# A change to a kernel

A Trainium2 kernel in raw Bass. Each change is traced through the code before it is run; then its result is given, and at the end why.

## The inputs

From the reference program:

~~~python
kernel_name = 'mk_adaln_ffn_d2_seqx_r8_5d3135'
~~~

The reference program's inputs, by name, type and shape:

~~~text
x: float32 [128, 32, 512]
cond_128: float32 [128, 128]
fside_S_0: float32 [32]
L0_cond_W0: float32 [128, 128]
L0_cond_b0: float32 [128]
L0_cond_W1: float32 [128, 128]
L0_cond_b1: float32 [128]
L0_cond_W2: float32 [128, 8]
L0_cond_b2: float32 [8]
L0_cond_weight: float32 [8, 32, 32, 1]
L0_cond_bias_k: float32 [8, 32]
L0_ffn_W_base: float32 [512, 512]
L0_ffn_b_base: float32 [512]
L0_ffn_enc0: float32 [32, 512]
L0_ffn_enc1: float32 [8, 512]
L0_ffn_coefs0: float32 [3, 512, 32]
L0_ffn_coefs1: float32 [3, 512, 8]
L0_ffn_mask0: bool [3, 512, 32]
L0_ffn_mask1: bool [3, 512, 8]
L1_cond_weight: float32 [32, 8, 9]
L1_cond_c_weight: float32 [32, 128]
L1_ffn_w1: float32 [1376, 512]
L1_ffn_w2: float32 [512, 1376]
L1_ffn_w3: float32 [1376, 512]
~~~

## The kernel

This version passes the check below. Parts that the changes do not touch are left out, as marked.

~~~python
import concourse.bass as bass
from concourse import mybir
from contextlib import ExitStack
FP32 = mybir.dt.float32
BF16 = mybir.dt.bfloat16
FP32R = mybir.dt.float32r
ALU = mybir.AluOpType
ACT = mybir.ActivationFunctionType
AX = mybir.AxisListType
P = 128
BATCH, CH, H = 128, 32, 512
PH = 4
Q = H // PH
TB = P // CH
TILES = BATCH // TB
KATT = 8
EXPERTS = 3
RANK = 40
GROUPS, TAPS = 4, 9
GC = CH // GROUPS
SLOTS = TAPS + 2 * (PH - 1)
HID = 1376
HK = (HID + P - 1) // P
HL = HID - (HK - 1) * P
CHUNKS = [(0, 464), (464, 464), (928, 448)]
NC = len(CHUNKS)
CW = 464
EGROUPS = [(0, 4), (4, 8), (8, HK)]
COND_OPS = 3 * P + KATT + CH + 2
COND_ROWS = H + CH + KATT
EPS = 1e-5
MAGIC = 12582912.0
U1 = 4
WEFF_BANKS = (2, 3, 6, 4)
WPARTS = (HK + 1) // 2
LOAD_STEPS = 1
STAGE0 = 21
def build(nc, x, cond_ops, cond_rows, expert_ops, wbT, enc, coefs, masks, fT, convw, fw1, fw3, fw2, out):
    ctx = ExitStack()
    with ctx:
        def sb(name, shape, dt):
            return ctx.enter_context(nc.sbuf_tensor(name, shape, dt))
        def sem(name):
            return ctx.enter_context(nc.semaphore(name))
        x1_all = sb("x1_all", [P, TILES, H], FP32)
        zq_all = sb("zq_all", [P, TILES, PH, P], BF16)
        up_q = [sb(f"up_q{n}", [P, PH, HID], BF16) for n in range(2)]
        down_q = sb("down_q", [P, HK, H], BF16)
        step = sb("step", [P, TILES], FP32)
        ident = sb("ident", [P, P], FP32)
        identb = sb("identb", [P, P], BF16)
        wsum = sb("wsum", [P, 3, WPARTS], FP32)
        wtot = sb("wtot", [P, 3, WPARTS], FP32)
        wmean = sb("wmean", [P, 3], FP32)
        whalf = sb("whalf", [P, 3], FP32)
        REGION = 9664
        region = sb("region", [P, REGION], FP32)
        used = [0]
        def cut(n):
            used[0] += n
            assert used[0] <= REGION, used[0]
            return region[:, used[0] - n:used[0]]
        mixw = cut(TILES * P).rearrange("p (t c) -> p t c", t=TILES)
        neg = cut(HID // 2).bitcast(BF16)
        xs = cut(U1 * H).rearrange("p (s r q) -> p s r q", s=U1, r=PH)
        rows3 = cut(TILES * P // 2).bitcast(BF16)
        zb0 = cut(TB * Q)
        zqn = cut(TB * Q // 2).bitcast(BF16).rearrange("p (b q) -> p b q", b=TB)
        used[0] = 0
        gate = cut(2 * HID).rearrange("p (s n) -> p s n", s=2)
        g = cut(2 * HID).rearrange("p (s n) -> p s n", s=2)
        gmag = cut(HID)
        gq = cut(HID).bitcast(BF16).rearrange("p (s n) -> p s n", s=2)
        hT = cut(HK * P).bitcast(BF16).rearrange("p (s k c) -> p s k c", s=2, k=HK)
        weff = [sb(f"weff{n}", [P, PH, H], FP32R) for n in range(2)]
        yT = [sb(f"yT{n}", [P, PH, P], FP32R) for n in range(2)]
        toep = [sb(f"toep{n}", [P, SLOTS, CH], FP32R) for n in range(2)]
        x1s = [sb(f"x1s{n}", [P, TB, Q + 2], FP32R) for n in range(2)]
        x1p = [sb(f"x1p{s}", [P, TB, Q + 2], FP32) for s in range(2)]
        ctxb = sb("ctxb", [P, BATCH], FP32)
        zb1 = sb("zb1", [P, TB * Q], FP32)
        zb = [b.rearrange("p (b q) -> p b q", b=TB) for b in (zb0, zb1[:])]
        zs = sb("zs", [P, TB, Q], FP32)
        zmax = sb("zmax", [P, TB], FP32)
        mraw = sb("mraw", [TB, CH], FP32)
        step1 = sb("step1", [TB, CH], FP32)
        scale = sb("scale", [TB, PH, CH], FP32)
        scale1 = sb("scale1", [TB, CH], FP32)
        stepd = sb("stepd", [TB, TB, CH], FP32)
        ones4 = sb("ones4", [TB, 1], FP32)
        ft_sb = x1_all[:, 0:4, :]
        wb_sb = x1_all[:, 4:8, :]
        cf_sb = x1_all[:, 9, 0:EXPERTS * PH * RANK].rearrange("p (e n) -> p e n", e=EXPERTS)
        mcf = x1_all[:, 8, 0:EXPERTS * PH * RANK].rearrange("p (e n) -> p e n", e=EXPERTS)
        cfs = x1_all[:, 10, 0:2 * PH * RANK].rearrange("p (a n) -> p a n", a=2)
        mk_sb = x1_all[:, 15, H // 2:H // 2 + EXPERTS * PH * RANK // 4].bitcast(mybir.dt.uint8).rearrange("p (e n) -> p e n", e=EXPERTS)
        co_sb = x1_all[:, 12, 0:COND_OPS]
        cond_sb, w0_sb, w1c_sb = (co_sb[:, n * P:(n + 1) * P] for n in range(3))
        w2c_sb = co_sb[:, 3 * P:3 * P + KATT]
        cw_sb = co_sb[:, 3 * P + KATT:3 * P + KATT + CH]
        b0_sb = co_sb[:, COND_OPS - 2:COND_OPS - 1]
        b1_sb = co_sb[:, COND_OPS - 1:COND_OPS]
# ... lines 103 to 110 left out
        cr_sb = x1_all[0:1, 17:19, :].rearrange("p a n -> p (a n)")[:, 0:COND_ROWS]
        bb_sb, fs_sb, b2_sb = cr_sb[:, 0:H], cr_sb[:, H:H + CH], cr_sb[:, H + CH:COND_ROWS]
        enc_sb = x1_all[0:RANK, 14, :]
        g_sb = x1_all[0:RANK, 11, :]
        attT = x1_all[0:KATT, 16, 0:BATCH]
        eo_sb = zq_all[0:KATT, 8:13, :, :].rearrange("p t r c -> p (t r c)").bitcast(FP32)[:, 0:CH * CH + CH]
        kw_sb = eo_sb[:, 0:CH * CH]
        bk_sb = eo_sb[:, CH * CH:CH * CH + CH]
        cbv = x1_all[:, 16, 192:256]
        cbr = x1_all[:, 16, 256:320].rearrange("p (a n) -> p a n", a=2)
        ctxr = x1_all[:, 16, 320:448].rearrange("p (r c) -> p r c", r=PH)
        cbs = x1_all[:, 16, 448:496].bitcast(BF16).rearrange("p (k n) -> p k n", k=3)
        toep_raw = zs[:].rearrange("p b q -> p (b q)")[:, 0:SLOTS * CH].rearrange("p (s c) -> p s c", s=SLOTS)
        bbr = x1_all[0:1, 19:20, :]
        bbs = x1_all[0:1, 20, :].bitcast(BF16)[:, 0:H]
        bbs2 = x1_all[0:1, 20, :].bitcast(BF16)[:, H:2 * H]
        bbs3 = x1_all[0:1, 15, :].bitcast(BF16)
        bb3 = sb("bb3", [P, H], BF16)
        sel = sb("sel", [P, P], BF16)
        stage = x1_all[:, STAGE0:TILES, :].rearrange("p t n -> p (t n)")[:, 0:PH * HID]
        stage2 = x1_all[:, STAGE0:TILES, :].rearrange("p t n -> p (t n)")[:, 0:HK * H]
        ps = ctx.enter_context(nc.psum_tensor("ps", [P, 8, 512], FP32))
        zqT = ps[:, 7, 0:TB * P // 2].bitcast(BF16)
        gT = ps[:, 4:7, 0:4 * P // 2].bitcast(BF16)
        ld_cond = sem("ld_cond")
# ... lines 136 to 160 left out
        x_loaded = [sem(f"x_loaded{s}") for s in range(U1)]
        shuffled = [sem(f"shuffled{s}") for s in range(2)]
        yhigh_done = sem("yhigh_done")
        yT_mm, yT_ev = sem("yT_mm"), sem("yT_ev")
        x1_mm, x1_done = sem("x1_mm"), sem("x1_done")
        xhigh_done, xlow_done = sem("xhigh_done"), sem("xlow_done")
        z_mm, zb_done, zmax_done, zmaxT_mm = sem("z_mm"), sem("zb_done"), sem("zmax_done"), sem("zmaxT_mm")
        mixw_zeroed = sem("mixw_zeroed")
        mraw_done, step_done, scale_done = sem("mraw_done"), sem("step_done"), sem("scale_done")
        srep_mm, zs_done, zqn_done = sem("srep_mm"), sem("zs_done"), sem("zqn_done")
        scale1_done = sem("scale1_done")
        zqT_mm, zq_done = sem("zqT_mm"), sem("zq_done")
        steps_kept = sem("steps_kept")
        gpart_done = sem("gpart_done")
        rowdeq_done = sem("rowdeq_done")
        up_mm, gate_done, g_done = sem("up_mm"), sem("gate_done"), sem("g_done")
        gmax_done, gstep_done, gscale_done, gdeq_done = sem("gmax_done"), sem("gstep_done"), sem("gscale_done"), sem("gdeq_done")
        gmag_done, gq_done, hT_mm, hT_done = sem("gmag_done"), sem("gq_done"), sem("hT_mm"), sem("hT_done")
        down_mm, y_done, stored = sem("down_mm"), sem("y_done"), sem("stored")
        rowdeq = sb("rowdeq", [P, 2, 2], FP32)
        gmax = sb("gmax", [P, NC], FP32)
        gst = sb("gst", [P, 2, 4], FP32)
        def weight_parts(w):
            if w < 2:
                return [(P, stage[:, r * HID:(r + 1) * HID], up_q[w][:, r, :], HID) for r in range(PH)]
            parts = [(P, stage2[:, 2 * c * H:2 * (c + 1) * H],
                      down_q[:, 2 * c:2 * c + 2, :].rearrange("p k n -> p (k n)"), 2 * H)
                     for c in range((HK - 1) // 2)]
            return parts + [(HL, stage2[0:HL, (HK - 1) * H:HK * H], down_q[0:HL, HK - 1, :], H)]
        def mix_copy(copy, oq, j):
            src = ps[CH * oq:CH * oq + CH, 0:2, :].rearrange("p k n -> p (k n)").rearrange(
                "p (g t j) -> p g t j", t=TILES, j=TB)[:, :, :, j]
            dst = mixw[CH * j:CH * j + CH, :, j * CH + oq:(j + 1) * CH:4].rearrange("p t g -> p g t")
            return copy(dst, src)
        block = ctx.enter_context(nc.Block())
        @block.sync
        def _(sp):
            sp.dma_start(co_sb, cond_ops).then_inc(ld_cond, 16)
            sp.dma_start(cr_sb, cond_rows).then_inc(ld_rows1, 16)
            sp.dma_start(eo_sb, expert_ops).then_inc(ld_exp, 16)
            sp.dma_start(cf_sb, coefs).then_inc(ld_coef, 16)
            sp.dma_start(mk_sb, masks).then_inc(ld_coef, 16)
            sp.dma_start(xs[:, 0], x[0]).then_inc(x_loaded[0], 16)
            sp.dma_start(ft_sb, fT).then_inc(ld_fold, 16)
            sp.dma_start(enc_sb, enc).then_inc(ld_fold, 16)
            sp.dma_start(wb_sb, wbT).then_inc(ld_wb, 16)
            for t in range(1, U1):
                sp.dma_start(xs[:, t], x[t]).then_inc(x_loaded[t], 16)
            sp.wait_ge(zeroed, 1)
            sp.wait_ge(cb_done, 1)
            for k in range(3):
                sp.dma_start(rows3[k:k + 1, :].rearrange("p (b o) -> p b o", b=BATCH), cbs[:, k, :]).then_inc(ld_rows, 16)
            sp.wait_ge(bb_done, 1)
            for k, part in enumerate((bbs, bbs2, bbs3[:, 0:H])):
                sp.dma_start(bb3[k:k + 1, :], part).then_inc(ld_rows, 16)
            for r in range(PH):
                for gr in range(GROUPS):
                    p0 = gr * GC * PH + r
                    sp.dma_start(toep_raw[p0:p0 + (GC - 1) * PH + 1:PH, PH - 1 + r:PH - 1 + r + TAPS, gr * GC:(gr + 1) * GC],
                                 convw[gr]).then_inc(ld_conv, 16)
            def shuffle(k, u):
                d = 2 + u
                s, tile = d % 2, 4 * k + d
                sp.wait_ge(x1_done, tile + 1)
                for b in range(TB):
                    sp.dma_start(x1p[s][:, b, 1:Q + 1],
                                 x1_all[b * CH:(b + 1) * CH, tile, :]).then_inc(shuffled[s], 16)
                if not (isinstance(k, int) and tile + U1 >= TILES):
                    sp.dma_start(xs[:, d % U1], x[tile + U1]).then_inc(x_loaded[d % U1], 16)
            shuffle(0, -2)
            shuffle(0, -1)
            with sp.Fori(0, 6) as k:
                for u in range(U1):
                    shuffle(k, u)
            for u in range(6):
                shuffle(6, u)
            with sp.Fori(0, TILES) as t:
                sp.wait_ge(y_done, t + 1)
                sp.dma_start(out[t], x1_all[:, t, :]).then_inc(stored, 16)
            sp.wait_ge(stored, 16 * TILES)
        @block.gpsimd
        def _(pool):
            n = [0]
            def link(ins):
                n[0] += 1
                ins.then_inc(pool0, 1)
                pool.wait_ge(pool0, n[0])
            nc.gpsimd.memset(ones1, 1.0)
            link(nc.gpsimd.memset(ident[:], 0.0))
            link(nc.gpsimd.affine_select(out=ident[:], in_=ident[:], compare_op=ALU.not_equal, fill=1.0,
                                         base=0, pattern=[[-1, P]], channel_multiplier=1))
            nc.gpsimd.nop().then_inc(consts, 1)
            nc.gpsimd.memset(bb3[:], 0.0)
            nc.gpsimd.memset(rows3.bitcast(FP32), 0.0)
            nc.gpsimd.memset(toep_raw, 0.0)
            nc.gpsimd.memset(ones4[:], 1.0)
            link(nc.gpsimd.memset(sel[:], 0.0))
            nc.gpsimd.memset(sel[0:3, :], 1.0)
            nc.gpsimd.tensor_copy(identb[:], ident[:])
            nc.gpsimd.memset(x1p[0][:], 0.0)
            nc.gpsimd.memset(x1p[1][:], 0.0)
            link(nc.gpsimd.memset(wsum[:], 0.0))
            nc.gpsimd.nop().then_inc(zeroed, 1)
            for r in (2, 3):
                pool.wait_ge(weff_high, r + 1)
                nc.gpsimd.tensor_tensor(weff[1][:, r, :], wb_sb[:, r, :], weff[0][:, r, :].bitcast(FP32),
                                        ALU.subtract).then_inc(weff_ev_pool, 1)
            for w in range(3):
                parts = weight_parts(w)
                pool.wait_ge(w_abs, PH * w + len(parts))
                link(nc.gpsimd.partition_all_reduce(wtot[:, w, :], wsum[:, w, :], P, bass.bass_isa.ReduceOp.add))
                for i in range(1, len(parts)):
                    link(nc.gpsimd.tensor_tensor(wtot[:, w, 0:1], wtot[:, w, 0:1], wtot[:, w, i:i + 1], ALU.add))
                link(nc.gpsimd.tensor_scalar(wmean[:, w:w + 1], wtot[:, w, 0:1], 1.0 / (H * HID), EPS,
                                             ALU.mult, ALU.max))
                link(nc.gpsimd.tensor_scalar(whalf[:, w:w + 1], wmean[:, w:w + 1], -0.5, None, ALU.mult))
                nc.gpsimd.nop().then_inc(w_half, 1)
                for i, (rows, src, dst, width) in enumerate(parts):
                    link(nc.gpsimd.tensor_scalar(neg[0:rows, 0:width], src, whalf[0:rows, w:w + 1], None, ALU.is_lt))
                    pool.wait_ge(w_above, PH * w + i + 1)
                    link(nc.gpsimd.tensor_tensor(dst, dst, neg[0:rows, 0:width], ALU.subtract))
                    nc.gpsimd.nop().then_inc(w_free, 1)
        @block.scalar
        def _(act):
            def raw_parts(w):
                src = (fw1, fw3, fw2)[w]
                if w < 2:
                    return [(stage[:, r * HID:(r + 1) * HID], src[:, r, :], r + 1) for r in range(PH)]
                parts = [(stage2[:, k * H:(k + 2) * H].rearrange("p (k n) -> p k n", n=H),
                          src[k * P:(k + 2) * P, :].rearrange("(k p) n -> p k n", p=P),
                          min(PH, -(-(k + 2) * H // HID))) for k in range(0, HK - 1, 2)]
                return parts + [(stage2[0:HL, (HK - 1) * H:HK * H], src[(HK - 1) * P:HID, :], PH)]
            def weight_load(w, done):
                if w and done:
                    act.wait_ge(w_free, PH * (w - 1) + done)
                for dst, raw, needs in raw_parts(w):
                    if needs == done or w == 0:
                        act.dma_start(dst, raw).then_inc(ld_w, 16)
            def weight_sum(w, parts):
                act.wait_ge(ld_w, 16 * (PH * w + len(weight_parts(w))))
                for i in parts:
                    rows, src, dst, width = weight_parts(w)[i]
                    nc.scalar.activation(dst, src, ACT.Abs, accum_out=wsum[0:rows, w, i:i + 1]).then_inc(w_abs, 1)
            def weight_sign(w, i):
                rows, src, dst, width = weight_parts(w)[i]
                if i == 0:
                    act.wait_ge(w_half, w + 1)
                nc.scalar.activation(dst, src, ACT.Sign, bias=whalf[0:rows, w:w + 1]).then_inc(w_sign, 1)
            def weight_above(w, i):
                dst = weight_parts(w)[i][2]
                act.wait_ge(w_sign, PH * w + i + 1)
                nc.scalar.activation(dst, dst, ACT.Relu).then_inc(w_above, 1)
                if w < 2 and i:
                    weight_load(w + 1, i)
            act.wait_ge(ld_cond, 16)
            act.wait_ge(h1_mm, 1)
            nc.scalar.activation(h1_sb, ps[:, 6, 0:BATCH], ACT.Gelu, bias=b0_sb).then_inc(h1_act, 1)
            act.wait_ge(h2_mm, 1)
            nc.scalar.activation(h2_sb, ps[:, 6, 128:256], ACT.Gelu, bias=b1_sb).then_inc(h2_act, 1)
            act.wait_ge(nmax_done, 1)
            nc.scalar.activation(e_sb, ps[:, 7, 0:KATT], ACT.Exp, bias=nmax, accum_out=esum).then_inc(exp_act, 1)
            act.wait_ge(mixw_zeroed, 1)
            act.wait_ge(aggw_mm, 1)
            for oq in (2, 3):
                for j in range(TB):
                    mix_copy(nc.scalar.copy, oq, j).then_inc(mix_ev, 1)
            act.wait_ge(ld_rows, 16 * 6)
            act.wait_ge(zeroed, 1)
            weight_load(0, 0)
            for r in range(PH):
                act.wait_ge(weff_sum, r + 1)
                nc.scalar.copy(weff[0][:, r, :], wb_sb[:, r, :]).then_inc(weff_high, 1)
            act.wait_ge(ld_conv, 16 * PH * GROUPS)
            nc.scalar.copy(toep[0][:], toep_raw).then_inc(toep_high, 1)
            weight_sum(0, range(2))
            def add_bias(k, d):
                t = 4 * k + d
                act.wait_ge(z_mm, t + 1)
                if not (isinstance(k, int) and t < 2):
                    act.wait_ge(zs_done, t - 1)
                nc.scalar.nop()
                for b in range(TB):
                    ins = nc.scalar.activation(zb[d % 2][:, b, :], ps[:, 4 + d % 2, b * Q:(b + 1) * Q],
                                               ACT.Identity, bias=ctxb[:, bass.ds(TB * t + b, 1)])
                ins.then_inc(zb_done, 1)
            def split_x1(k, d):
                t = 4 * k + d
                act.wait_ge(shuffled[d % 2], 16 * TB * (2 * k + d // 2 + 1))
                nc.scalar.copy(x1s[0][:].rearrange("p b q -> p (b q)"),
                               x1p[d % 2][:].rearrange("p b q -> p (b q)")).then_inc(xhigh_done, 1)
            def keep_zq(k, d):
                t = 4 * k + d
                act.wait_ge(zqT_mm, t + 1)
                nc.scalar.nop()
                nc.scalar.copy(zq_all[:, t].rearrange("p r (b c) -> p r b c", b=TB),
                               zqT.rearrange("p (b r c) -> p r b c", b=TB, r=PH)).then_inc(zq_done, 1)
            def act_step1(k, d, bias=True, split=True, keep=True, between=None, after=None):
                if bias:
                    add_bias(k, d - 2)
                if between:
                    between[0](*between[1:])
                if split:
                    split_x1(k, d - 1)
                if keep:
                    keep_zq(k, d - 4)
                if after:
                    after[0](*after[1:])
# ... lines 368 to 380 left out
            act_step1(0, 1, bias=False, keep=False, after=(weight_sum, 0, range(2, PH)))
            act.wait_ge(ctxb_ev, 1)
            for t in range(2, TILES - 1):
                act_step1(0, t, keep=t > 3, between=between.get(t), after=after.get(t))
            def silu(k, u, c):
                t = 2 * k + u
                c0, width = CHUNKS[c]
                bank = 2 * ((NC * u + c) % 2)
                act.wait_ge(up_mm, NC * t + c + 1)
                if c == 0:
                    act.wait_ge(rowdeq_done, t + 1)
                nc.scalar.activation(gate[:, u, c0:c0 + width], ps[:, bank, 0:width], ACT.Silu,
                                     scale=rowdeq[:, u, 0:1]).then_inc(gate_done, 1)
            act_step1(7, 3)
            silu(0, 0, 0)
# ... lines 396 to 399 left out
            def evacuate(k, u):
                t = 2 * k + u
                s = u % 2
                for e, (k0, k1) in enumerate(EGROUPS):
                    act.wait_ge(hT_mm, NC * t + e + 1)
                    if e == 0 and not (isinstance(k, int) and t < 2):
                        act.wait_ge(down_mm, t - 1)
                    rows = [(P, k0, k1)] if k1 < HK else [(P, k0, k1 - 1), (HL, k1 - 1, k1)]
                    for p, a, b in rows:
                        ins = nc.scalar.copy(hT[0:p, s, a:b, :].rearrange("p k c -> p (k c)"),
                                             gT[0:p, e, (a - k0) * P:(b - k0) * P])
                    ins.then_inc(hT_done, 1)
            def act_step(k, u):
                silu(k, u, 0)
                silu(k, u, 1)
                evacuate(*((k, 0) if u else (k - 1, 1)))
                silu(k, u, 2)
# ... lines 417 to 422 left out
        def _(dve):
            n = [0]
            def link(ins):
                n[0] += 1
                ins.then_inc(dve0, 1)
                dve.wait_ge(dve0, n[0])
            V = nc.vector
            def evac_y(k, d):
                t = 4 * k + d
                high, low = (part[:].rearrange("p r c -> p (r c)") for part in yT)
                dve.wait_ge(yT_mm, t + 1)
                V.tensor_copy(high, ps[:, d % 2, :]).then_inc(yhigh_done, 1)
                dve.wait_ge(yhigh_done, t + 1)
                V.tensor_tensor(low, ps[:, d % 2, :], high.bitcast(FP32), ALU.subtract).then_inc(yT_ev, 1)
# ... lines 437 to 439 left out
            link(V.tensor_tensor(cfs[:, 1, :], mcf[:, 0, :], mcf[:, 1, :], ALU.add))
            V.tensor_tensor(cfs[:, 0, :], cfs[:, 1, :], mcf[:, 2, :], ALU.add).then_inc(cfs_done, 1)
            dve.wait_ge(logit_mm, 1)
            V.tensor_reduce(nmax, ps[:, 7, 0:KATT], AX.X, ALU.max, negate=True).then_inc(nmax_done, 1)
            dve.wait_ge(exp_act, 1)
            link(V.reciprocal(einv, esum))
            V.tensor_scalar(att, e_sb, einv, None, ALU.mult).then_inc(att_done, 1)
            dve.wait_ge(attT_mm, 1)
            V.tensor_copy(attT, ps[0:KATT, 7, 128:256]).then_inc(attT_done, 1)
# ... lines 449 to 456 left out
            V.tensor_copy(ctxr, cbv[:, CH:2 * CH].rearrange("p (one c) -> p one c", one=1)
                          .to_broadcast([P, PH, CH])).then_inc(ctxr_done, 1)
            dve.wait_ge(ld_rows1, 16)
            link(V.tensor_copy(bbs, bb_sb))
            link(V.tensor_tensor(bbr[:, 0, :], bb_sb, bbs, ALU.subtract))
            link(V.tensor_copy(bbs2, bbr[:, 0, :]))
            link(V.tensor_tensor(bbr[:, 0, :], bbr[:, 0, :], bbs2, ALU.subtract))
            V.tensor_copy(bbs3[:, 0:H], bbr[:, 0, :]).then_inc(bb_done, 1)
            dve.wait_ge(g_mm, 1)
# ... lines 466 to 472 left out
            for r in range(PH):
                dve.wait_ge(weff_mm, r + 1)
                V.tensor_tensor(wb_sb[:, r, :], ps[:, WEFF_BANKS[r], :], wb_sb[:, r, :], ALU.add).then_inc(weff_sum, 1)
            for r in range(2):
                dve.wait_ge(weff_high, r + 1)
                V.tensor_tensor(weff[1][:, r, :], wb_sb[:, r, :], weff[0][:, r, :].bitcast(FP32),
                                ALU.subtract).then_inc(weff_ev, 1)
            evac_y(0, 0)
            dve.wait_ge(ld_rows, 16 * 6)
            def absmax_z(k, d):
                t = 4 * k + d
                dve.wait_ge(zb_done, t + 1)
                V.tensor_reduce(zmax[:], zb[d % 2], AX.X, ALU.max, apply_absolute_value=True).then_inc(zmax_done, 1)
            def row_scale(k, d):
                t = 4 * k + d
                dve.wait_ge(zmaxT_mm, t + 1)
                V.tensor_reduce(mraw[:], ps[0:TB, 6, 0:P].rearrange("p (r c) -> p c r", r=PH), AX.X,
                                ALU.max).then_inc(mraw_done, 1)
                dve.wait_ge(mraw_done, t + 1)
                V.tensor_scalar(step1[:], mraw[:], EPS, 1.0 / 127.0, ALU.max, ALU.mult).then_inc(step_done, 1)
                dve.wait_ge(step_done, t + 1)
                V.tensor_tensor(stepd[:], step1[:].rearrange("p (one c) -> p one c", one=1).to_broadcast([TB, TB, CH]),
                                ident[0:TB, 0:TB].rearrange("p (b one) -> p b one", one=1)
                                .to_broadcast([TB, TB, CH]), ALU.mult)
                V.reciprocal(scale1[:], step1[:]).then_inc(scale1_done, 1)
                dve.wait_ge(scale1_done, t + 1)
                V.tensor_copy(scale[:], scale1[:].rearrange("p (one c) -> p one c", one=1)
                              .to_broadcast([TB, PH, CH])).then_inc(scale_done, 1)
            def low_x1(k, d):
                t = 4 * k + d
                dve.wait_ge(xhigh_done, t + 1)
                V.tensor_tensor(x1s[1][:], x1p[d % 2][:], x1s[0][:].bitcast(FP32), ALU.subtract).then_inc(xlow_done, 1)
            def add_residual(k, d):
                t = 4 * k + d
                dve.wait_ge(x1_mm, t + 1)
                V.tensor_tensor(x1_all[:, t, :], ps[:, 2 + d % 2, :],
                                xs[:, d % U1].rearrange("p r q -> p (r q)"), ALU.add).then_inc(x1_done, 1)
            def quantise_z(k, d):
                t = 4 * k + d
                dve.wait_ge(srep_mm, t + 1)
                V.tensor_tensor(zs[:], zb[d % 2], ps[:, 6, P:P + TB].rearrange("p (b one) -> p b one", one=1)
                                .to_broadcast([P, TB, Q]), ALU.mult).then_inc(zs_done, 1)
                V.tensor_copy(step[:, bass.ds(t, 1)], ps[:, 6, P + TB:P + TB + 1]).then_inc(steps_kept, 1)
                dve.wait_ge(zs_done, t + 1)
                if not (isinstance(k, int) and t < 1):
                    dve.wait_ge(zqT_mm, t)
                V.tensor_scalar(zqn.rearrange("p b q -> p (b q)"), zs[:].rearrange("p b q -> p (b q)"),
                                MAGIC, MAGIC, ALU.add, ALU.subtract).then_inc(zqn_done, 1)
            def dve_step(k, d, b=True, a=True, c=True, q=True, z=True):
                if q:
                    absmax_z(k, d - 2)
                if b:
                    add_residual(k, d)
                if c:
                    low_x1(k, d - 1)
                if a:
                    evac_y(k, d + 1)
                if z:
                    quantise_z(k, d - 3)
                if q:
                    row_scale(k, d - 2)
            dve_step(0, 0, c=False, q=False, z=False)
            dve.wait_ge(toep_high, 1)
            V.tensor_tensor(toep[1][:], toep_raw, toep[0][:].bitcast(FP32), ALU.subtract)
            dve.wait_ge(ctxb_mm, 1)
            V.tensor_copy(ctxb[:], ps[:, 5, 128:256]).then_inc(ctxb_ev, 1)
# ... lines 539 to 548 left out
            def row_factors(k, u):
                t = 2 * k + u
                V.tensor_scalar(rowdeq[:, u, :], wmean[:, 0:2], step[:, bass.ds(t, 1)], None,
                                ALU.mult).then_inc(rowdeq_done, 1)
            def gated(k, u, c):
                t = 2 * k + u
                c0, width = CHUNKS[c]
                bank = 2 * ((NC * u + c) % 2) + 1
                if c == 0:
                    dve.wait_ge(rowdeq_done, t + 1)
                dve.wait_ge(gate_done, NC * t + c + 1)
                if c == 0 and not (isinstance(k, int) and t < 2):
                    dve.wait_ge(gq_done, t - 1)
                V.scalar_tensor_tensor(g[:, u, c0:c0 + width], ps[:, bank, 0:width], rowdeq[:, u, 1:2],
                                       gate[:, u, c0:c0 + width], ALU.mult, ALU.mult).then_inc(g_done, 1)
                dve.wait_ge(g_done, NC * t + c + 1)
                V.tensor_reduce(gmax[:, c:c + 1], g[:, u, c0:c0 + width], AX.X, ALU.max,
                                apply_absolute_value=True).then_inc(gpart_done, 1)
            def quantise_g(k, u, last=False):
                t = 2 * k + u
                dve.wait_ge(gpart_done, NC * (t + 1))
                V.tensor_reduce(gst[:, u, 0:1], gmax[:], AX.X, ALU.max).then_inc(gmax_done, 1)
                dve.wait_ge(gmax_done, t + 1)
                V.tensor_scalar(gst[:, u, 1:2], gst[:, u, 0:1], EPS, 1.0 / 127.0, ALU.max, ALU.mult).then_inc(gstep_done, 1)
                dve.wait_ge(gstep_done, t + 1)
                V.reciprocal(gst[:, u, 2:3], gst[:, u, 1:2]).then_inc(gscale_done, 1)
                dve.wait_ge(gscale_done, t + 1)
                if not (isinstance(k, int) and t < 2):
                    dve.wait_ge(hT_mm, NC * (t - 1))
                if last:
                    for e, (k0, k1) in enumerate(EGROUPS):
                        cols = slice(k0 * P, min(k1 * P, HID))
                        V.tensor_scalar(gmag[:, cols], g[:, u, cols], gst[:, u, 2:3], MAGIC, ALU.mult,
                                        ALU.add).then_inc(gmag_done, 1)
                        dve.wait_ge(gmag_done, t + e + 1)
                        V.tensor_scalar(gq[:, u, cols], gmag[:, cols], MAGIC, None, ALU.subtract).then_inc(gq_done, 1)
                else:
                    V.tensor_scalar(gmag, g[:, u, :], gst[:, u, 2:3], MAGIC, ALU.mult, ALU.add).then_inc(gmag_done, 1)
                    dve.wait_ge(gmag_done, t + 1)
                    V.tensor_scalar(gq[:, u, :], gmag, MAGIC, None, ALU.subtract).then_inc(gq_done, 1)
                V.tensor_scalar(gst[:, u, 3:4], gst[:, u, 1:2], wmean[:, 2:3], None, ALU.mult).then_inc(gdeq_done, 1)
            def finish(k, u):
                t = 2 * k + u
                dve.wait_ge(down_mm, t + 1)
                dve.wait_ge(gdeq_done, t + 1)
                V.scalar_tensor_tensor(x1_all[:, t, :], ps[:, 7, :], gst[:, u, 3:4], x1_all[:, t, :],
                                       ALU.mult, ALU.add).then_inc(y_done, 1)
            def dve_step2(k, u, last=False):
                for c in range(NC):
                    gated(k, u, c)
                if not last:
                    row_factors(*((k + 1, 0) if u else (k, 1)))
                quantise_g(k, u, last)
                finish(*((k, 0) if u else (k - 1, 1)))
            dve.wait_ge(w_free, 2 * PH + WPARTS)
            dve.wait_ge(steps_kept, TILES - 4)
            row_factors(0, 0)
            dve_step(7, 3, a=False)
            dve_step(7, 4, b=False, a=False)
            row_factors(0, 1)
            gated(0, 0, 0)
            gated(0, 0, 1)
            absmax_z(7, 3)
            quantise_z(7, 2)
            gated(0, 0, 2)
            row_scale(7, 3)
            quantise_z(7, 3)
            dve.wait_ge(steps_kept, TILES)
            quantise_g(0, 0)
            dve_step2(0, 1)
            with dve.Fori(1, TILES // 2 - 1) as k:
                dve_step2(k, 0)
                dve_step2(k, 1)
            dve_step2(TILES // 2 - 1, 0)
            dve_step2(TILES // 2 - 1, 1, last=True)
            finish(TILES // 2 - 1, 1)
        @block.tensor
        def _(pe):
            mm = nc.tensor.matmul
            pe.wait_ge(ld_cond, 16)
            mm(ps[:, 6, 0:BATCH], w0_sb, cond_sb, start=True, stop=True).then_inc(h1_mm, 1)
            pe.wait_ge(consts, 1)
            pe.wait_ge(ld_rows1, 16)
            mm(ps[:, 5, CH:2 * CH], cond_sb, cw_sb, start=True, stop=False)
            mm(ps[:, 5, CH:2 * CH], ones1, fs_sb, start=False, stop=True).then_inc(ctx_mm, 1)
            pe.wait_ge(h1_act, 1)
            mm(ps[:, 6, 128:256], w1c_sb, h1_sb, start=True, stop=True).then_inc(h2_mm, 1)
            pe.wait_ge(h2_act, 1)
            mm(ps[:, 7, 0:KATT], h2_sb, w2c_sb, start=True, stop=False)
            mm(ps[:, 7, 0:KATT], ones1, b2_sb, start=False, stop=True).then_inc(logit_mm, 1)
            pe.wait_ge(att_done, 1)
            nc.tensor.transpose(ps[0:KATT, 7, 128:256], att, ident[:]).then_inc(attT_mm, 1)
            pe.wait_ge(attT_done, 1)
            pe.wait_ge(ld_exp, 16)
            mm(ps[:, 5, 0:CH], attT, bk_sb, start=True, stop=True).then_inc(aggb_mm, 1)
            pe.wait_ge(cfs_done, 1)
            pe.wait_ge(ld_fold, 32)
# ... lines 646 to 653 left out
            pe.wait_ge(ctxr_done, 1)
            nc.tensor.transpose(ps[:, 5, 128:256], ctxr.rearrange("p r c -> p (r c)"), ident[:]).then_inc(ctxb_mm, 1)
            pe.wait_ge(g_ev, 1)
            for r in range(PH):
                mm(ps[:, WEFF_BANKS[r], :], enc_sb[:, r * Q:(r + 1) * Q], g_sb, start=True, stop=True).then_inc(weff_mm, 1)
            pe.wait_ge(mix_ev, 16)
            pe.wait_ge(ld_rows, 16 * 6)
            def mix(k, d):
                t = 4 * k + d
                o = ps[:, d % 2, :]
                pe.wait_ge(x_loaded[d % U1], 16 * (k + d // U1 + 1))
                if not (isinstance(k, int) and t < 2):
                    pe.wait_ge(yT_ev, t - 1)
                rows = rows3[:, bass.ds(t * P, P)].rearrange("p (one c) -> p one c", one=1).to_broadcast([P, PH, P])
                mm(o, sel[:], rows, start=True, stop=False)
                for r in range(PH):
                    last = mm(o[:, r * P:(r + 1) * P], xs[:, d % U1, r, :], mixw[:, t, :],
                              start=False, stop=(r == PH - 1))
                last.then_inc(yT_mm, 1)
            def ffn0(k, d):
                t = 4 * k + d
                o = ps[:, 2 + d % 2, :]
                pe.wait_ge(yT_ev, t + 1)
                if not (isinstance(k, int) and t < 2):
                    pe.wait_ge(x1_done, t - 1)
                mm(o, sel[:], bb3[:], start=True, stop=False)
                for r in range(PH):
                    if isinstance(k, int) and t == 0:
                        pe.wait_ge(*((weff_ev, r + 1) if r < 2 else (weff_ev_pool, r - 1)))
                    for n, (yn, wn) in enumerate(((0, 0), (0, 1), (1, 0))):
                        last = mm(o, yT[yn][:, r, :], weff[wn][:, r, :],
                                  start=False, stop=(r == PH - 1 and n == 2))
                last.then_inc(x1_mm, 1)
            def conv(k, d):
                t = 4 * k + d
                pe.wait_ge(xlow_done, t + 1)
                for dq in (-1, 0, 1):
                    s0 = 2 * PH - 1 - PH * dq
                    for n, (wn, xn) in enumerate(((0, 0), (0, 1), (1, 0))):
                        last = mm(ps[:, 4 + d % 2, :], toep[wn][:, s0:s0 + PH, :].rearrange("p r c -> p (r c)"),
                                  x1s[xn][:, :, 1 + dq:1 + dq + Q], start=(dq == -1 and n == 0), stop=(dq == 1 and n == 2))
                last.then_inc(z_mm, 1)
            def transpose_q(k, d):
                t = 4 * k + d
                pe.wait_ge(zqn_done, t + 1)
                if not (isinstance(k, int) and t < 1):
                    pe.wait_ge(zq_done, t)
                for b in range(TB):
                    last = nc.tensor.transpose(zqT[:, b * P:(b + 1) * P], zqn[:, b, :], identb[:])
                last.then_inc(zqT_mm, 1)
            def transpose_max(k, d):
                t = 4 * k + d
                pe.wait_ge(zmax_done, t + 1)
                nc.tensor.transpose(ps[0:TB, 6, 0:P], zmax[:], ident[:]).then_inc(zmaxT_mm, 1)
            def spread_scale(k, d):
                t = 4 * k + d
                pe.wait_ge(scale_done, t + 1)
                mm(ps[:, 6, P + TB:P + TB + 1], stepd[:].rearrange("p b c -> p (b c)"), ones4[:], start=True, stop=True)
                nc.tensor.transpose(ps[:, 6, P:P + TB], scale[:].rearrange("p r c -> p (r c)"),
                                    ident[0:TB, 0:TB]).then_inc(srep_mm, 1)
            def pe_step(k, d, c=True, q=True, z=True, tq=True):
                ffn0(k, d)
                if tq:
                    transpose_q(k, d - 4)
                if q:
                    transpose_max(k, d - 2)
                mix(k, d + 1)
                if z:
                    spread_scale(k, d - 3)
                if c:
                    conv(k, d - 1)
            mix(0, 0)
# ... lines 726 to 735 left out
            def up(k, u, c):
                t = 2 * k + u
                c0, width = CHUNKS[c]
                bank = 2 * ((NC * u + c) % 2)
                if not (isinstance(k, int) and NC * t + c < 2):
                    pe.wait_ge(g_done, NC * t + c - 1)
                for r in range(PH):
                    for half in range(2):
                        last = mm(ps[:, bank + half, 0:width], zq_all[:, t, r, :],
                                  up_q[half][:, r, c0:c0 + width], start=(r == 0), stop=(r == PH - 1))
                last.then_inc(up_mm, 1)
            def transpose_group(k, u, e, last=False):
                t = 2 * k + u
                if last:
                    pe.wait_ge(gq_done, t + e + 1)
                if not (isinstance(k, int) and t < 1):
                    pe.wait_ge(hT_done, NC * (t - 1) + e + 1)
                k0, k1 = EGROUPS[e]
                for c in range(k0, k1):
                    w = P if c < HK - 1 else HL
                    last = nc.tensor.transpose(gT[0:w, e, (c - k0) * P:(c - k0 + 1) * P], gq[:, u, c * P:c * P + w], identb[:])
                last.then_inc(hT_mm, 1)
            def transpose_g(k, u):
                pe.wait_ge(gq_done, 2 * k + u + 1)
                for e in range(NC):
                    transpose_group(k, u, e)
            def down_group(k, u, e):
                t = 2 * k + u
                pe.wait_ge(hT_done, NC * t + e + 1)
                for c in range(*EGROUPS[e]):
                    w = P if c < HK - 1 else HL
                    last = mm(ps[:, 7, :], hT[0:w, u, c, :], down_q[0:w, c, :], start=(c == 0), stop=(c == HK - 1))
                return last
            def down(k, u):
                t = 2 * k + u
                if not (isinstance(k, int) and t < 1):
                    pe.wait_ge(y_done, t)
                for e in range(NC):
                    last = down_group(k, u, e)
                last.then_inc(down_mm, 1)
            def pe_step2(k, u):
                before = (k, 0) if u else (k - 1, 1)
                up(k, u, 0)
                up(k, u, 1)
                transpose_g(*before)
                up(k, u, 2)
                down(*before)
            pe.wait_ge(w_free, 2 * PH + WPARTS)
            ffn0(7, 3)
            transpose_q(7, -1)
# ... lines 786 to 818 left out
def fourier():
    import numpy as np
    n = np.arange(H)
    f = np.zeros((H, H))
    f[0] = np.sqrt(H) / H
    for k in range(1, (H - 1) // 2 + 1):
        angle = 2 * np.pi * ((k * n) % H) / H
        f[2 * k - 1] = np.sqrt(H / 2.0) * 2 / H * np.cos(angle)
        f[2 * k] = np.sqrt(H / 2.0) * 2 / H * np.sin(angle)
    f[H - 1] = np.sqrt(H) / H * np.where(n % 2, -1.0, 1.0)
    return (f * 0.5).astype(np.float32)
def kernel(**inputs):
# ... lines 831 to 834 left out
    def phase(m):
        return m.reshape(m.shape[:-1] + (Q, PH)).swapaxes(-1, -2).reshape(m.shape)
    def chunked(m):
        return m.reshape(-1, P, m.shape[-1]).transpose(1, 0, 2)
    def per_expert(c0, c1):
        c = np.concatenate([c0, c1], axis=-1)
        return c.reshape(EXPERTS, PH, P, RANK).transpose(2, 0, 1, 3).reshape(P, EXPERTS, PH * RANK)
# ... lines 842 to 859 left out
    for name, m in arrays.items():
        feeds["in_" + name] = np.ascontiguousarray(m)
        args.append(nc.dram_tensor("in_" + name, m.shape, mybir.dt.from_np(m.dtype), kind="ExternalInput").ap())
    args.append(nc.dram_tensor("out", (TILES, P, H), FP32, kind="ExternalOutput").ap())
# ... lines 864 to 868 left out
~~~

## The check

Each version is built for the chip and then run in the instruction-level simulator with its race detector on. The run must end, and the outputs must be finite and agree with the reference within bounds. A version can fail by a data race, a semaphore race, a deadlock, NaN or inf, wrong values, a read of memory that it has not written, or a refusal by the build. The simulator fills memory that was never written with NaN and refuses most reads of bytes that still belong to an earlier tile.

## Change 1, to the kernel above

~~~diff
--- before.py
+++ after.py
@@ -33,6 +33,7 @@
 U1 = 4
 WEFF_BANKS = (2, 3, 6, 4)
 WPARTS = (HK + 1) // 2
+LATE = 8
 LOAD_STEPS = 1
 STAGE0 = 21
 def build(nc, x, cond_ops, cond_rows, expert_ops, wbT, enc, coefs, masks, fT, convw, fw1, fw3, fw2, out):
@@ -50,7 +51,7 @@
         ident = sb("ident", [P, P], FP32)
         identb = sb("identb", [P, P], BF16)
         wsum = sb("wsum", [P, 3, WPARTS], FP32)
-        wtot = sb("wtot", [P, 3, WPARTS], FP32)
+        wtot = sb("wtot", [P, WPARTS], FP32)
         wmean = sb("wmean", [P, 3], FP32)
         whalf = sb("whalf", [P, 3], FP32)
         REGION = 9664
@@ -80,14 +81,11 @@
         ctxb = sb("ctxb", [P, BATCH], FP32)
         zb1 = sb("zb1", [P, TB * Q], FP32)
         zb = [b.rearrange("p (b q) -> p b q", b=TB) for b in (zb0, zb1[:])]
-        zs = sb("zs", [P, TB, Q], FP32)
         zmax = sb("zmax", [P, TB], FP32)
-        mraw = sb("mraw", [TB, CH], FP32)
         step1 = sb("step1", [TB, CH], FP32)
+        stepb = sb("stepb", [TB, TILES, CH], FP32)
         scale = sb("scale", [TB, PH, CH], FP32)
         scale1 = sb("scale1", [TB, CH], FP32)
-        stepd = sb("stepd", [TB, TB, CH], FP32)
-        ones4 = sb("ones4", [TB, 1], FP32)
         ft_sb = x1_all[:, 0:4, :]
         wb_sb = x1_all[:, 4:8, :]
         cf_sb = x1_all[:, 9, 0:EXPERTS * PH * RANK].rearrange("p (e n) -> p e n", e=EXPERTS)
@@ -120,7 +118,7 @@
         cbr = x1_all[:, 16, 256:320].rearrange("p (a n) -> p a n", a=2)
         ctxr = x1_all[:, 16, 320:448].rearrange("p (r c) -> p r c", r=PH)
         cbs = x1_all[:, 16, 448:496].bitcast(BF16).rearrange("p (k n) -> p k n", k=3)
-        toep_raw = zs[:].rearrange("p b q -> p (b q)")[:, 0:SLOTS * CH].rearrange("p (s c) -> p s c", s=SLOTS)
+        toep_raw = zb1[:, 0:SLOTS * CH].rearrange("p (s c) -> p s c", s=SLOTS)
         bbr = x1_all[0:1, 19:20, :]
         bbs = x1_all[0:1, 20, :].bitcast(BF16)[:, 0:H]
         bbs2 = x1_all[0:1, 20, :].bitcast(BF16)[:, H:2 * H]
@@ -170,7 +168,8 @@
         srep_mm, zs_done, zqn_done = sem("srep_mm"), sem("zs_done"), sem("zqn_done")
         scale1_done = sem("scale1_done")
         zqT_mm, zq_done = sem("zqT_mm"), sem("zq_done")
-        steps_kept = sem("steps_kept")
+        step_kept = sem("step_kept")
+        steps_spread, steps_spread_late = sem("steps_spread"), sem("steps_spread_late")
         gpart_done = sem("gpart_done")
         rowdeq_done = sem("rowdeq_done")
         up_mm, gate_done, g_done = sem("up_mm"), sem("gate_done"), sem("g_done")
@@ -227,13 +226,21 @@
                                  x1_all[b * CH:(b + 1) * CH, tile, :]).then_inc(shuffled[s], 16)
                 if not (isinstance(k, int) and tile + U1 >= TILES):
                     sp.dma_start(xs[:, d % U1], x[tile + U1]).then_inc(x_loaded[d % U1], 16)
+                if not (isinstance(k, int) and k == 0):
+                    spread_step(tile - 3, steps_spread_late if isinstance(k, int) and k else steps_spread)
+            def spread_step(tile, done):
+                sp.wait_ge(step_kept, tile + 1)
+                sp.dma_start(step[:, bass.ds(tile, 1)], stepb[:, tile, :]).then_inc(done, 16)
             shuffle(0, -2)
             shuffle(0, -1)
+            shuffle(0, 0)
             with sp.Fori(0, 6) as k:
                 for u in range(U1):
-                    shuffle(k, u)
-            for u in range(6):
+                    shuffle(k, u + 1)
+            for u in range(1, 6):
                 shuffle(6, u)
+            for tile in range(TILES - 3, TILES):
+                spread_step(tile, steps_spread_late)
             with sp.Fori(0, TILES) as t:
                 sp.wait_ge(y_done, t + 1)
                 sp.dma_start(out[t], x1_all[:, t, :]).then_inc(stored, 16)
@@ -253,7 +260,6 @@
             nc.gpsimd.memset(bb3[:], 0.0)
             nc.gpsimd.memset(rows3.bitcast(FP32), 0.0)
             nc.gpsimd.memset(toep_raw, 0.0)
-            nc.gpsimd.memset(ones4[:], 1.0)
             link(nc.gpsimd.memset(sel[:], 0.0))
             nc.gpsimd.memset(sel[0:3, :], 1.0)
             nc.gpsimd.tensor_copy(identb[:], ident[:])
@@ -268,10 +274,10 @@
             for w in range(3):
                 parts = weight_parts(w)
                 pool.wait_ge(w_abs, PH * w + len(parts))
-                link(nc.gpsimd.partition_all_reduce(wtot[:, w, :], wsum[:, w, :], P, bass.bass_isa.ReduceOp.add))
+                link(nc.gpsimd.partition_all_reduce(wtot[:], wsum[:, w, :], P, bass.bass_isa.ReduceOp.add))
                 for i in range(1, len(parts)):
-                    link(nc.gpsimd.tensor_tensor(wtot[:, w, 0:1], wtot[:, w, 0:1], wtot[:, w, i:i + 1], ALU.add))
-                link(nc.gpsimd.tensor_scalar(wmean[:, w:w + 1], wtot[:, w, 0:1], 1.0 / (H * HID), EPS,
+                    link(nc.gpsimd.tensor_tensor(wtot[:, 0:1], wtot[:, 0:1], wtot[:, i:i + 1], ALU.add))
+                link(nc.gpsimd.tensor_scalar(wmean[:, w:w + 1], wtot[:, 0:1], 1.0 / (H * HID), EPS,
                                              ALU.mult, ALU.max))
                 link(nc.gpsimd.tensor_scalar(whalf[:, w:w + 1], wmean[:, w:w + 1], -0.5, None, ALU.mult))
                 nc.gpsimd.nop().then_inc(w_half, 1)
@@ -337,7 +343,7 @@
                 t = 4 * k + d
                 act.wait_ge(z_mm, t + 1)
                 if not (isinstance(k, int) and t < 2):
-                    act.wait_ge(zs_done, t - 1)
+                    act.wait_ge(zqn_done, t - 1)
                 nc.scalar.nop()
                 for b in range(TB):
                     ins = nc.scalar.activation(zb[d % 2][:, b, :], ps[:, 4 + d % 2, b * Q:(b + 1) * Q],
@@ -486,15 +492,13 @@
             def row_scale(k, d):
                 t = 4 * k + d
                 dve.wait_ge(zmaxT_mm, t + 1)
-                V.tensor_reduce(mraw[:], ps[0:TB, 6, 0:P].rearrange("p (r c) -> p c r", r=PH), AX.X,
+                V.tensor_reduce(step1[:], ps[0:TB, 6, 0:P].rearrange("p (r c) -> p c r", r=PH), AX.X,
                                 ALU.max).then_inc(mraw_done, 1)
                 dve.wait_ge(mraw_done, t + 1)
-                V.tensor_scalar(step1[:], mraw[:], EPS, 1.0 / 127.0, ALU.max, ALU.mult).then_inc(step_done, 1)
+                V.tensor_scalar(step1[:], step1[:], EPS, 1.0 / 127.0, ALU.max, ALU.mult).then_inc(step_done, 1)
                 dve.wait_ge(step_done, t + 1)
-                V.tensor_tensor(stepd[:], step1[:].rearrange("p (one c) -> p one c", one=1).to_broadcast([TB, TB, CH]),
-                                ident[0:TB, 0:TB].rearrange("p (b one) -> p b one", one=1)
-                                .to_broadcast([TB, TB, CH]), ALU.mult)
                 V.reciprocal(scale1[:], step1[:]).then_inc(scale1_done, 1)
+                V.tensor_copy(stepb[:, t, :], step1[:]).then_inc(step_kept, 1)
                 dve.wait_ge(scale1_done, t + 1)
                 V.tensor_copy(scale[:], scale1[:].rearrange("p (one c) -> p one c", one=1)
                               .to_broadcast([TB, PH, CH])).then_inc(scale_done, 1)
@@ -510,13 +514,12 @@
             def quantise_z(k, d):
                 t = 4 * k + d
                 dve.wait_ge(srep_mm, t + 1)
-                V.tensor_tensor(zs[:], zb[d % 2], ps[:, 6, P:P + TB].rearrange("p (b one) -> p b one", one=1)
+                V.tensor_tensor(zb[d % 2], zb[d % 2], ps[:, 6, P:P + TB].rearrange("p (b one) -> p b one", one=1)
                                 .to_broadcast([P, TB, Q]), ALU.mult).then_inc(zs_done, 1)
-                V.tensor_copy(step[:, bass.ds(t, 1)], ps[:, 6, P + TB:P + TB + 1]).then_inc(steps_kept, 1)
                 dve.wait_ge(zs_done, t + 1)
                 if not (isinstance(k, int) and t < 1):
                     dve.wait_ge(zqT_mm, t)
-                V.tensor_scalar(zqn.rearrange("p b q -> p (b q)"), zs[:].rearrange("p b q -> p (b q)"),
+                V.tensor_scalar(zqn.rearrange("p b q -> p (b q)"), zb[d % 2].rearrange("p b q -> p (b q)"),
                                 MAGIC, MAGIC, ALU.add, ALU.subtract).then_inc(zqn_done, 1)
             def dve_step(k, d, b=True, a=True, c=True, q=True, z=True):
                 if q:
@@ -601,7 +604,7 @@
                 quantise_g(k, u, last)
                 finish(*((k, 0) if u else (k - 1, 1)))
             dve.wait_ge(w_free, 2 * PH + WPARTS)
-            dve.wait_ge(steps_kept, TILES - 4)
+            dve.wait_ge(steps_spread, 16 * (TILES - LATE))
             row_factors(0, 0)
             dve_step(7, 3, a=False)
             dve_step(7, 4, b=False, a=False)
@@ -613,9 +616,9 @@
             gated(0, 0, 2)
             row_scale(7, 3)
             quantise_z(7, 3)
-            dve.wait_ge(steps_kept, TILES)
             quantise_g(0, 0)
             dve_step2(0, 1)
+            dve.wait_ge(steps_spread_late, 16 * LATE)
             with dve.Fori(1, TILES // 2 - 1) as k:
                 dve_step2(k, 0)
                 dve_step2(k, 1)
@@ -708,9 +711,8 @@
             def spread_scale(k, d):
                 t = 4 * k + d
                 pe.wait_ge(scale_done, t + 1)
-                mm(ps[:, 6, P + TB:P + TB + 1], stepd[:].rearrange("p b c -> p (b c)"), ones4[:], start=True, stop=True)
-                nc.tensor.transpose(ps[:, 6, P:P + TB], scale[:].rearrange("p r c -> p (r c)"),
-                                    ident[0:TB, 0:TB]).then_inc(srep_mm, 1)
+                mm(ps[:, 6, P:P + TB], scale[:].rearrange("p r c -> p (r c)"), ident[0:TB, 0:TB],
+                   start=True, stop=True).then_inc(srep_mm, 1)
             def pe_step(k, d, c=True, q=True, z=True, tq=True):
                 ffn0(k, d)
                 if tq:
~~~

### Trace

1. Hunks in order.
 - `LATE = 8` is added.
 - `wtot` shrinks from [P,3,6] to [P,6].
 - `zs`, `mraw`, `stepd` and `ones4` go, and `stepb` [4,32,32] FP32 arrives.
 - `toep_raw` moves from `zs` to `zb1`.
 - `steps_kept` gives way to `step_kept`, `steps_spread` and `steps_spread_late`.
 - On sync, the shuffle loop shifts by one tile and each tile's step row goes by DMA to a column of `step`.
 - On gpsimd, the `ones4` memset goes and `wtot` is reused for each w.
 - On scalar, `add_bias` waits on `zqn_done` in place of `zs_done`.
 - On vector, `row_scale` works in place in `step1` and copies it to `stepb`; `quantise_z` works in place in `zb`; the waits on the steps change.
 - On tensor, `spread_scale` is a single matmul to bank 6.

2. Space is tight, so bytes per partition are added.
 - x1_all 65536, zq_all 32768, up_q 22016 and down_q 11264 give 131584.
 - step 128, ident 512, identb 256, wsum 72, wtot 24, wmean and whalf 24 give 132600.
 - region 38656 gives 171256. weff 16384, yT 4096, toep 3840, x1s 4160 and x1p 4160 give 203896.
 - ctxb 512, zb1 2048, zmax 16, step1 128, stepb 4096, scale 512 and scale1 128 give 211336.
 - bb3 1024, sel 256, rowdeq 16, gmax 12 and gst 32 give 212676.
 The Trainium skill's SBUF page leaves about 208 KiB, which is about 212,800. That leaves roughly 150 bytes. Rounding each small tensor up to 32 bytes would add 124, still inside. Lines 103 to 110 are left out; `ones1` is used without `[:]`, as the slices of `x1_all` are. It fits on the printed allocations.

3. `wtot` reuse: `partition_all_reduce(wtot[:], wsum[:, w, :]...)` has matching [P,6] shapes. Every user of `wtot` is inside `link`, which waits for completion. The reduce for w=1 follows the finished `wmean` read for w=0.

4. Does `toep_raw` on `zb1` collide with `zb[1]`? It needs 15*32 = 480 of 512 floats. The gpsimd memset comes before `zeroed`, and the DMAs into it follow sync's wait on that. Readers are scalar's `toep[0]` copy and vector's `toep[1]` subtraction. The first `zb[1]` write is `add_bias` for tile 1, after `z_mm` >= 2. That needs `xlow_done` >= 2, and `low_x1` is issued on the strict-FIFO vector queue behind the subtraction, which itself waited for `toep_high`. Both reads precede the write.

5. Sync loop. Calls with u = -2, -1, 0 give tiles 0, 1, 2. The Fori has d = 3..6: k=0 gives tiles 3..6, k=3 gives 15..18, k=5 gives 23..26. The tail u = 1..5 gives 27..31. Parity and slot come from d, and 4k leaves both unchanged. Loads reach x[30] in the loop; tile 27 loads x[31]; later ones skip. Every tile appears once.

6. Spread counts. In the loop `spread_step(tile - 3, steps_spread)` covers tiles 0..23: 24 DMAs, 384 = 16*(32-8). With k=6, columns 24..28 go to the late semaphore, then `range(TILES - 3, TILES)` adds 29..31: eight DMAs, 128 = 16*8. Vector waits only for each total, so several DMAs in flight cannot satisfy either wait early.

7. Can sync block on `step_kept`? After shuffling tile n it waits for the copy of tile n-3. That copy is in vector's step n-1, while shuffle n already waited for `x1_done` from step n. At n=27 the copy of tile 24 belongs to step 26. The wait is always met by then. At the tail, columns 29, 30 and 31 need `row_scale` in steps 31 and "7,4" and then `row_scale(7, 3)`, none of which waits for sync beyond shuffle 31.

8. Vector's `wait_ge(steps_spread, 384)` stands where the old code required 28 kept steps from `quantise_z`, so steps through 30 are issued. Tile 23's row was copied in step 25, and shuffle 26 needs only `x1_done` 27. The late wait comes after `dve_step2(0, 1)`; sync's preceding work needs only finished rows. No cycle arises there.

9. Which columns are read before the late wait? `row_factors(0, 0)`, `(0, 1)` and `(1, 0)` read columns 0, 1, 2, all in the first group. Late DMAs write columns 24..31, which are disjoint bytes. From k=1 onward the loop calls `row_factors` only with everything landed.

10. DMA layout. Source [4,32] goes to destination [128,1]. Differing shapes with equal counts already occur: [32,512] into [128,128] in `shuffle`. Row-major order puts (b,c) on partition 32b+c, just where the removed matmul put `stepd` as `"p b c -> p (b c)"`. The source partition is dim 0, and the dynamic index is along the free dimension, so the addressing is legal.

11. `row_scale` in place: the reduce writes `step1`, `mraw_done` is awaited, `tensor_scalar` rewrites it, and `step_done` is awaited before both the reciprocal and the copy. The next reduce into `step1` lies behind these reads in vector order, with waits on later tensor work between. Each `stepb` row is written once, so its DMA reader has no later overwrite. `scale` is rewritten for tile n+1 after `quantise_z(n)` waited `srep_mm`.

12. `quantise_z` in place: `absmax_z` reads `zb` earlier on the same engine, and that read is covered by vector's waits on `zmaxT_mm` and `srep_mm`, since tensor waited `zmax_done` first. The product is awaited through `zs_done` before the rounding read. The next scalar write, for tile t, waits `zqn_done` >= t-1, meaning tile t-2 is rounded: same parity, correct. With the old `zs_done` it would have overwritten too soon; the changed wait covers it.

13. Does the stronger wait close a cycle? `add_bias` for tile t needs rounding t-2, which needs transpose t-3, which needs keep t-4. The scalar step of tile t's bias is t+2, and keep t-4 was at step t. On tensor, transpose t-3 is in step t+1 ahead of conv t, which bias t needs anyway. For tile 2, rounding 0 has no transpose wait. For tile 31, rounding 29 is in `dve_step(7, 4, ...)`, ahead of `gated`. The tail orders on tensor (786 to 818) and scalar (396 to 399) are left out, so that part is only consistent with the steady order.

14. Bank 6: the matmul gives scale.T times the 4x4 identity, [128,4], the same values as the transpose, with K=4 on both operands and fp32 throughout. `spread_scale(t)` waits `scale_done`, after the reduce's bank read. In the steady order the next bank write after it, `transpose_max(t+2)`, waits `zmax_done` of that tile, issued behind vector's read in `quantise_z(t)`. With `start=True` there are no stale bits to add.

15. Region overlay: `zb0` at floats 8880..9392 lies under `hT` (8256..9664). `hT` is first written after `hT_mm`, which needs `gq_done` from `quantise_g(0, 0)`, issued after `quantise_z(7, 3)`. The in-place writes to `zb0` are finished by then.

16. Weighing: no fault is found. The riskiest new access is the in-place `zb` product against scalar's refill, closed by `act.wait_ge(zqn_done, t - 1)`. What remains uncertain is the roughly 150 bytes of room and the unseen tail order. The forecast is that the version passes.

Verdict before the run: it passes the check (chance of passing: 86 in 100).

### Result

The version passed the check.

## Why change 1 passed

A near version deadlocked:

~~~text
DeadlockException: Deadlock detected!
simulate(): machine quiescent with 45 timeline(s) still parked — deadlock:
  core 0 I-1020: parked on SemWait { wait: SyncWait { sync_type: semaphore, id: 178, ant_name: Some("up_mm"), wait_mode: sem_ge_imm, wait_value: Some(1), wait_reg: None }, receive_overhead_ns: 4 }
  core 0 I-1723: parked on SemWait { wait: SyncWait { sync_type: semaphore, id: 174, ant_name: Some("steps_spread"), wait_mode: sem_ge_imm, wait_value: Some(464), wait_reg: None }, receive_overhead_ns: 7 }
[cut]
~~~

From that version to this one:

~~~diff
--- before.py
+++ after.py
@@ -34,4 +34,5 @@
 WEFF_BANKS = (2, 3, 6, 4)
 WPARTS = (HK + 1) // 2
+LATE = 8
 LOAD_STEPS = 1
 STAGE0 = 21
@@ -226,6 +227,6 @@
                 if not (isinstance(k, int) and tile + U1 >= TILES):
                     sp.dma_start(xs[:, d % U1], x[tile + U1]).then_inc(x_loaded[d % U1], 16)
-                if not (isinstance(k, int) and tile < 3):
-                    spread_step(tile - 3, steps_spread)
+                if not (isinstance(k, int) and k == 0):
+                    spread_step(tile - 3, steps_spread_late if isinstance(k, int) and k else steps_spread)
             def spread_step(tile, done):
                 sp.wait_ge(step_kept, tile + 1)
@@ -604,5 +605,5 @@
                 finish(*((k, 0) if u else (k - 1, 1)))
             dve.wait_ge(w_free, 2 * PH + WPARTS)
-            dve.wait_ge(steps_spread, 16 * (TILES - 3))
+            dve.wait_ge(steps_spread, 16 * (TILES - LATE))
             row_factors(0, 0)
             dve_step(7, 3, a=False)
@@ -618,5 +619,5 @@
             quantise_g(0, 0)
             dve_step2(0, 1)
-            dve.wait_ge(steps_spread_late, 16 * 3)
+            dve.wait_ge(steps_spread_late, 16 * LATE)
             with dve.Fori(1, TILES // 2 - 1) as k:
                 dve_step2(k, 0)
~~~

The easiest place to break was vector's `dve.wait_ge(steps_spread, 16 * (TILES - LATE))`, placed before `dve_step(7, 3, a=False)`. Sync sends the step of tile n-3 only after `shuffle` of tile n, which first waits `x1_done` >= n+1. At that wait vector has issued residuals through tile 30 (inferred, since the start of the tail is left out). `x1_done` can therefore reach 31.

With `LATE = 8` the wait is 384, columns 0 to 23. Column 23 follows shuffle 26, which needs `x1_done` >= 27. Columns 24 to 31 count on `steps_spread_late`, awaited after `dve_step2(0, 1)`.

The near version waited for 16*(32-3) = 464, which the message prints for `steps_spread` at I-1723. Column 28 follows shuffle 31, which needs `x1_done` >= 32. Only `add_residual` for tile 31 gives that, and it sits inside the `dve_step(7, 3, a=False)` behind the wait. Vector and sync then wait on each other. The sync side is likely, as the printed part of the message does not show it. I-1020, parked on `up_mm`, is likely scalar's first `silu`, a follower.

The rule comes from the code: a wait may ask only for increments that need nothing later on its own queue. The kernel before the change counted `steps_kept` on vector itself, so no loop through sync existed.

The trace in hindsight. Step 8 decided it: `steps_spread` 384 needs shuffle 26 and `x1_done` 27, with steps through 30 already issued. Steps 6 and 7 supplied the counts: 24 early DMAs, eight late, and each shuffle ahead of its spread. Recounted and right are the 212676 bytes, the tiles 0..2, 3..26 and 27..31, and the region offsets 8880 and 8256.

Steps 2 (`ones1`) and 13 (tail order) rested partly on left-out lines, and step 8 inferred its position from the old wait for 28. The result settles the room and the tail order for the build and simulator; a chip run is not run.

To carry over. When a value kept on one engine is rerouted through another queue's DMA, take the last increment each wait asks for, list what that queue waits for before it, and check that none of it is issued behind the wait.
